# Value projection in the prologue split into bank halves, and the prologue order of the tensor, scalar and vector engines rearranged around it

A Trainium2 kernel in raw Bass, reviewed for correctness before it was run.

## The reference

~~~python
import numpy as np
import jax
import jax.numpy as jnp
def _softmax(x, axis=-1):
    return jax.nn.softmax(x, axis=axis)
def _gelu(x):
    return jax.nn.gelu(x, approximate=True)
def _silu(x):
    return jax.nn.silu(x)
def _sigmoid(x):
    return jax.nn.sigmoid(x)
def _layernorm(x, axis=-1, eps=1e-05):
    m = jnp.mean(x, axis=axis, keepdims=True)
    v = jnp.var(x, axis=axis, keepdims=True)
    return (x - m) / jnp.sqrt(v + eps)
def _scatter_add(tgt, idx, src, axis=0):
    return tgt.at[idx].add(src)
def _segment_sum(src, seg, n):
    return jax.ops.segment_sum(src, seg, n)
kernel_name = 'mk_adj_preln_d1_adj_r2_04ade3'
def setup_inputs(seed: int=0):
    np.random.seed(seed)
    _w = jnp.asarray
    def _rec_inputs():
        import jax
        import jax.numpy as jnp
        _gk = jax.random.key(seed)
        x = -0.0002928 + 1 * jax.random.normal(jax.random.fold_in(_gk, 1), (4096, 256), jnp.float32)
        _w = (1.0 + jnp.arange(4096, dtype=jnp.float32)) ** (-0.5)
        _w = _w / _w.mean()
        _pij = jnp.clip(0.000488281 * _w[:, None] * _w[None, :], 0.0, 1.0)
        _a = jax.random.uniform(jax.random.fold_in(_gk, 2), (4096, 4096)) < _pij
        _a = jnp.logical_or(_a, jnp.eye(4096, dtype=bool))
        _af = _a.astype(jnp.float32)
        _af = _af * jax.random.uniform(jax.random.fold_in(_gk, 3), (4096, 4096), jnp.float32, 0.05, 1)
        adj = _af
        return (x, adj)
    x, adj = _rec_inputs()
    def _L0_gnn_setup():
        import jax, jax.numpy as jnp
        import numpy as np
        N = 4096
        D = 256
        key = jax.random.key(seed)
        k_h, k_a, k_q, k_k, k_v = jax.random.split(key, 5)
        H = jax.random.normal(k_h, (N, D), dtype=jnp.float32)
        A = jax.random.uniform(k_a, (N, N), dtype=jnp.float32)
        W_Q = jax.random.uniform(k_q, (D, D), dtype=jnp.float32)
        W_K = jax.random.uniform(k_k, (D, D), dtype=jnp.float32)
        W_V = jax.random.uniform(k_v, (D, D), dtype=jnp.float32)
        return {'H': H, 'A': A, 'W_Q': W_Q, 'W_K': W_K, 'W_V': W_V}
    _L0_gnn_all = _L0_gnn_setup()
    _L0_gnn_in = {k: v for k, v in _L0_gnn_all.items() if k in ('W_Q', 'W_K', 'W_V')}
    del _L0_gnn_all
    return {'x': x, 'adj': adj, 'L0_gnn_W_Q': _L0_gnn_in['W_Q'], 'L0_gnn_W_K': _L0_gnn_in['W_K'], 'L0_gnn_W_V': _L0_gnn_in['W_V']}
def reference(x, adj, L0_gnn_W_Q, L0_gnn_W_K, L0_gnn_W_V):
    import jax
    import jax.numpy as jnp
    def _L0_gnn_ref(H, A, W_Q, W_K, W_V):
        import jax, jax.numpy as jnp
        import numpy as np
        N = 4096
        D = 256
        scale = 1.0 / jnp.sqrt(jnp.asarray(H.shape[1], dtype=H.dtype))
        HQ = H @ W_Q
        HK = H @ W_K
        scores = jnp.einsum('nd,md->nm', HQ, HK)
        scores = scores * A * scale
        attn = jax.nn.softmax(scores, axis=1)
        return attn @ (H @ W_V)
    h = jnp.maximum(_layernorm(x, axis=-1), 0.0)
    x = x + _L0_gnn_ref(h, adj, L0_gnn_W_Q, L0_gnn_W_K, L0_gnn_W_V)
    return x
_drawn_inputs = setup_inputs
def setup_inputs(seed=0):
    import zlib
    import numpy as np
    out = dict(_drawn_inputs(seed))
    spreads = {}
    factors = {}
    for name, (base, spread) in spreads.items():
        noise = np.random.default_rng([zlib.crc32(name.encode()), seed]).standard_normal(out[name].shape)
        drawn = base * np.exp(spread * noise) if base else spread * noise
        out[name] = jnp.asarray(drawn.astype(out[name].dtype))
    for name, factor in factors.items():
        out[name] = (out[name] * factor).astype(out[name].dtype)
    return out
~~~

## The kernel before

This version passed the check below.

~~~python
from contextlib import ExitStack
import concourse.bass as bass
from concourse import mybir
F32 = mybir.dt.float32
F16 = mybir.dt.float16
U32 = mybir.dt.uint32
ALU = mybir.AluOpType
ACT = mybir.ActivationFunctionType
AX_X = mybir.AxisListType.X
AX_XY = mybir.AxisListType.XY
ABSMAX = bass.bass_isa.ReduceOp.absmax
P = 128
BANK = 512
LN_EPS = 1e-5
LOWEST = -3.4e38
TINY = 1e-30
EXPONENT_BITS = 0x7F800000
H_UP = 16.0
W_TOP = 16.0
def gnn_layer(nc, x, adj, w_q, w_k, w_v, out):
    N, D = x.shape
    DC = D // P
    TILES = N // P
    CH = N // BANK
    PAIRS = CH // 2
    PAIR = 2 * BANK
    BPP = PAIR // P
    BPC = BANK // P
    GROUPS = TILES // BPC
    ABUFS = 4
    UNROLL = 4
    LEAD = 6
    LATE_V = 2
    G_STEP = 3
    assert CH == 8 and DC == 2 and TILES % UNROLL == 0 and GROUPS == CH
    x_tiles = x.rearrange("(t p) d -> t p d", p=P)
    adj_tiles = adj.rearrange("(t p) m -> t p m", p=P)
    x_groups = x.rearrange("(g b p) d -> g p b d", p=P, b=BPC)
    ctx = ExitStack()
    with ctx:
        def sb(name, shape, dt=F32):
            return ctx.enter_context(nc.sbuf_tensor(name, shape, dt))
        def sem(name):
            return ctx.enter_context(nc.semaphore(name))
        ident = sb("ident", [P, P])
        ln_eps = sb("ln_eps", [P, 1])
        w_in = sb("w_in", [P, 3, DC, D])
        wq_t = sb("wq_t", [P, DC, D])
        wk_t = sb("wk_t", [P, DC, D])
        m_raw = sb("m_raw", [P, DC, D])
        w_max = sb("w_max", [P, 2])
        w_gmax = sb("w_gmax", [P, 2])
        w_floor = sb("w_floor", [P, 2])
        w_pow = sb("w_pow", [P, 2])
        w_inv = sb("w_inv", [P, 2])
        w_up = sb("w_up", [P, 2])
        exp_scale = sb("exp_scale", [P, 1])
        neg_exp_scale = sb("neg_exp_scale", [P, 1])
        v_scale = sb("v_scale", [P, 1])
        m_hi = sb("m_hi", [P, DC, D], F16)
        m_lo = sb("m_lo", [P, DC, D], F16)
        wv_hi = sb("wv_hi", [P, DC, D], F16)
        wv_lo = sb("wv_lo", [P, DC, D], F16)
        bn = sb("bn", [P, TILES, 6])
        mean_var = sb("mean_var", [P, TILES, 2])
        std = sb("std", [P, TILES, 1])
        rstd = sb("rstd", [P, TILES, 1])
        neg_mean = sb("neg_mean", [P, TILES, 1])
        table_warm = sb("table_warm", [P, 2])
        ht_hi = sb("ht_hi", [P, DC, N], F16)
        ht_lo = sb("ht_lo", [P, DC, N], F16)
        v_hl = sb("v_hl", [P, TILES, 2 * D], F16)
        g_hi = sb("g_hi", [P, 2, DC, P], F16)
        g_lo = sb("g_lo", [P, 2, DC, P], F16)
        prob = sb("prob", [P, ABUFS, N])
        p_max = sb("p_max", [P, 2, PAIRS])
        exp_bias = sb("exp_bias", [P, 2])
        p_sum = sb("p_sum", [P, 2, PAIRS])
        p_tot = sb("p_tot", [P, 2])
        p_inv = sb("p_inv", [P, 2])
        o_scale = sb("o_scale", [P, 2])
        parts = sb("parts", [P, PAIRS, 2, PAIR], F16)
        parts_t = sb("parts_t", [P, PAIRS, 2, BPP, P], F16)
        x_out = sb("x_out", [P, 2, D])
        x_rows = prob[:, 2:4, :].rearrange("p a (g b d) -> p (a g) b d", b=BPC, d=D)
        ps_s = ctx.enter_context(nc.psum_tensor("ps_s", [P, 2, PAIR], F32))
        ps_g = ctx.enter_context(nc.psum_tensor("ps_g", [P, 2, BANK], F32))
        ps_o = ctx.enter_context(nc.psum_tensor("ps_o", [P, 2, BANK], F32))
        w_loaded = [sem(f"w_loaded{n}") for n in range(3)]
        x_loaded = [sem(f"x_loaded{g}") for g in range(GROUPS)]
        adj_loaded = [sem(f"adj_loaded{b}") for b in range(ABUFS)]
        res_loaded = [sem(f"res_loaded{b}") for b in range(2)]
        stored = sem("stored")
        ident_zero = sem("ident_zero")
        ident_ready = sem("ident_ready")
        eps_ready = sem("eps_ready")
        w_transposed = sem("w_transposed")
        wq_t_ready = sem("wq_t_ready")
        wk_t_ready = sem("wk_t_ready")
        m_product = sem("m_product")
        m_raw_ready = sem("m_raw_ready")
        w_max_ready = sem("w_max_ready")
        w_gmax_ready = sem("w_gmax_ready")
        w_chain = sem("w_chain")
        w_up_ready = sem("w_up_ready")
        w_hi_ready = sem("w_hi_ready")
        w_lo_ready = sem("w_lo_ready")
        bn_done = sem("bn_done")
        var_ready = sem("var_ready")
        std_ready = sem("std_ready")
        rstd_ready = sem("rstd_ready")
        norm_ready = sem("norm_ready")
        ht_full = sem("ht_full")
        ht_hi_done = sem("ht_hi_done")
        ht_lo_done = sem("ht_lo_done")
        v_full = sem("v_full")
        v_hi_done = sem("v_hi_done")
        v_lo_done = sem("v_lo_done")
        g_full = sem("g_full")
        g_hi_done = sem("g_hi_done")
        g_lo_done = sem("g_lo_done")
        score_full = sem("score_full")
        scaled = sem("scaled")
        bias_ready = sem("bias_ready")
        exp_done = sem("exp_done")
        high_done = sem("high_done")
        low_done = sem("low_done")
        turned = [sem(f"turned{q}") for q in range(PAIRS)]
        weighed = sem("weighed")
        o_chain = sem("o_chain")
        out_ready = sem("out_ready")
        waited_dve = sem("waited_dve")
        waited_sp = sem("waited_sp")
        block = ctx.enter_context(nc.Block())
        def lin(i, per, k):
            return i * per + k
        def main_turns(eng, body):
            with eng.Fori(0, TILES // UNROLL - 1) as i:
                for j in range(UNROLL):
                    body(i, j, False)
            for j in range(UNROLL):
                body(TILES // UNROLL - 1, j, True)
        def there(j, last):
            return not last or j < UNROLL
        @block.sync
        def _(sp):
            sp.dma_start(x_rows[:, 0], x_groups[0]).then_inc(x_loaded[0], 16)
            for n, w in enumerate((w_v, w_q, w_k)):
                sp.dma_start(w_in[:, n, :, :], w.rearrange("(c p) n -> p c n", p=P)).then_inc(w_loaded[n], 16)
            for g in range(1, GROUPS):
                sp.dma_start(x_rows[:, g], x_groups[g]).then_inc(x_loaded[g], 16)
                if g == 3:
                    sp.dma_start(prob[:, 0, :], adj_tiles[0]).then_inc(adj_loaded[0], 16)
            sp.dma_start(prob[:, 1, :], adj_tiles[1]).then_inc(adj_loaded[1], 16)
            for t in range(2):
                sp.dma_start(x_out[:, t, :], x_tiles[t]).then_inc(res_loaded[t], 16)
            for b in (2, 3):
                sp.wait_ge(ht_full, (b - 1) * GROUPS // 2)
                sp.dma_start(prob[:, b, :], adj_tiles[b]).then_inc(adj_loaded[b], 16)
            def await_count(semaphore, count):
                sp.wait_ge(semaphore, count)
                if not isinstance(count, int):
                    sp.sem_inc(waited_sp, 1)
            def transpose_pair(i, j, q):
                await_count(low_done, lin(i, UNROLL * PAIRS, PAIRS * j + q + 1))
                if not (isinstance(i, int) and UNROLL * i + j == 0):
                    await_count(weighed, lin(i, UNROLL * PAIRS, PAIRS * (j - 1) + q + 1))
                sp.dma_start_transpose(parts_t[:, q].rearrange("p h b n -> p (h b) n"),
                                       parts[:, q].rearrange("p h m -> p (h m)")).then_inc(turned[q], 16)
            def load_adj(i, j):
                row = (UNROLL * i + j) * P
                sp.dma_start(prob[:, j % ABUFS, :], adj[bass.ds(row, P), :]).then_inc(adj_loaded[j % ABUFS], 16)
            for q in range(PAIRS):
                transpose_pair(0, 0, q)
            def tile_turn(i, j, last):
                if not last:
                    load_adj(i, j + ABUFS)
                if there(j + 1, last):
                    for q in range(PAIRS):
                        transpose_pair(i, j + 1, q)
                t = UNROLL * i + j
                await_count(out_ready, lin(i, UNROLL, j + 1))
                sp.dma_start(out[bass.ds(t * P, P), :], x_out[:, j % 2, :]).then_inc(stored, 16)
                await_count(stored, lin(i, 16 * UNROLL, 16 * (j + 1)))
                if there(j + 2, last):
                    sp.dma_start(x_out[:, j % 2, :], x[bass.ds((t + 2) * P, P), :]
                                 ).then_inc(res_loaded[j % 2], 16)
            main_turns(sp, tile_turn)
        @block.gpsimd
        def _(pool):
            nc.gpsimd.memset(ln_eps[:], LN_EPS / H_UP ** 2).then_inc(eps_ready, 1)
            nc.gpsimd.memset(ident[:], 0.0).then_inc(ident_zero, 1)
            pool.wait_ge(ident_zero, 1)
            nc.gpsimd.affine_select(out=ident[:], in_=ident[:], compare_op=ALU.not_equal, fill=1.0, base=0,
                                    pattern=[[-1, P]], channel_multiplier=1).then_inc(ident_ready, 1)
            for n in range(2):
                pool.wait_ge(w_max_ready, n + 1)
                nc.gpsimd.partition_all_reduce(w_gmax[:, n:n + 1], w_max[:, n:n + 1], P, ABSMAX
                                               ).then_inc(w_gmax_ready, 1)
        @block.tensor
        def _(pe):
            pe.wait_ge(ident_ready, 1)
            for n in range(2):
                pe.wait_ge(w_loaded[n + 1], 16)
                for k in range(DC):
                    for c in range(DC):
                        last = nc.tensor.transpose(ps_o[:, n, k * D + c * P:k * D + (c + 1) * P],
                                                   w_in[:, n + 1, c, k * P:(k + 1) * P], ident[:])
            last.then_inc(w_transposed, 1)
            def weight_product():
                pe.wait_ge(wq_t_ready, 1)
                pe.wait_ge(wk_t_ready, 1)
                for c in range(DC):
                    for k in range(DC):
                        last = nc.tensor.matmul(ps_s[:, 0, c * D:(c + 1) * D], wq_t[:, k, c * P:(c + 1) * P],
                                                wk_t[:, k, :], start=(k == 0), stop=(k == DC - 1))
                last.then_inc(m_product, 1)
            def transpose_h(g):
                pe.wait_ge(norm_ready, g + 1)
                if g > 0:
                    pe.wait_ge(ht_lo_done, g)
                for d in range(DC):
                    for b in range(BPC):
                        last = nc.tensor.transpose(ps_g[:, d, b * P:(b + 1) * P],
                                                   x_rows[:, g, b, d * P:(d + 1) * P], ident[:])
                last.then_inc(ht_full, 1)
            def project_v(g):
                pe.wait_ge(ht_lo_done, g + 1)
                if g > 0:
                    pe.wait_ge(v_lo_done, g)
                for b in range(BPC):
                    dst = ps_o[:, b // 2, (b % 2) * D:(b % 2 + 1) * D]
                    rows = slice((g * BPC + b) * P, (g * BPC + b + 1) * P)
                    for d in range(DC):
                        for n, (h, w) in enumerate(((ht_hi, wv_hi), (ht_hi, wv_lo), (ht_lo, wv_hi))):
                            last = nc.tensor.matmul(dst, h[:, d, rows], w[:, d, :],
                                                    start=(d == 0 and n == 0), stop=(d == DC - 1 and n == 2))
                last.then_inc(v_full, 1)
            def g_tile(i, j, bank):
                col = (UNROLL * i + j) * P
                for e in range(DC):
                    for d in range(DC):
                        for n, (m, h) in enumerate(((m_hi, ht_hi), (m_hi, ht_lo), (m_lo, ht_hi))):
                            last = nc.tensor.matmul(bank[:, e * P:(e + 1) * P], m[:, d, e * P:(e + 1) * P],
                                                    h[:, d, bass.ds(col, P)],
                                                    start=(d == 0 and n == 0), stop=(d == DC - 1 and n == 2))
                last.then_inc(g_full, 1)
            def score_chunk(i, j, s):
                if s % 2 == 0 and not (isinstance(i, int) and UNROLL * i + j == 0 and s < 4):
                    pe.wait_ge(scaled, lin(i, UNROLL * PAIRS, PAIRS * j + s // 2 - 1))
                if s == 0:
                    pe.wait_ge(g_lo_done, lin(i, UNROLL, j + 1))
                b = j % 2
                dst = ps_s[:, (s // 2) % 2, (s % 2) * BANK:(s % 2 + 1) * BANK]
                cols = slice(s * BANK, (s + 1) * BANK)
                for d in range(DC):
                    for n, (g, h) in enumerate(((g_hi, ht_hi), (g_hi, ht_lo), (g_lo, ht_hi))):
                        last = nc.tensor.matmul(dst, g[:, b, d, :], h[:, d, cols],
                                                start=(d == 0 and n == 0), stop=(d == DC - 1 and n == 2))
                if s % 2 == 1:
                    last.then_inc(score_full, 1)
            def weigh_values(i, j, s):
                q = s // 2
                if s % 2 == 0:
                    pe.wait_ge(turned[q], lin(i, 16 * UNROLL, 16 * (j + 1)))
                for b in range(BPC):
                    m = s * BPC + b
                    col = (s % 2) * BPC + b
                    nc.tensor.matmul(ps_o[:, j % 2, :], parts_t[:, q, 0, col, :], v_hl[:, m, :],
                                     start=(m == 0), stop=False)
                    last = nc.tensor.matmul(ps_o[:, j % 2, 0:D], parts_t[:, q, 1, col, :],
                                            v_hl[:, m, 0:D], start=False, stop=(m == TILES - 1))
                if s % 2 == 1:
                    last.then_inc(weighed, 1)
            transpose_h(0)
            weight_product()
            transpose_h(1)
            pe.wait_ge(w_lo_ready, 1)
            project_v(0)
            pe.wait_ge(w_lo_ready, 2)
            g_tile(0, 0, ps_s[:, 1, :])
            for g in range(GROUPS):
                pe.wait_ge(ht_lo_done, g + 1)
                score_chunk(0, 0, g)
                if g + 2 < GROUPS:
                    transpose_h(g + 2)
                if g + 1 < GROUPS - LATE_V:
                    project_v(g + 1)
            g_tile(0, 1, ps_g[:, 1, :])
            g_tile(0, 2, ps_g[:, 0, :])
            for s in range(LEAD):
                if s % 2 == 0 and s // 2 < LATE_V:
                    project_v(GROUPS - LATE_V + s // 2)
                score_chunk(0, 1, s)
            pe.wait_ge(v_lo_done, GROUPS)
            def tile_turn(i, j, last):
                for r in range(CH):
                    if r < CH - LEAD:
                        if there(j + 1, last):
                            score_chunk(i, j + 1, r + LEAD)
                    elif there(j + 2, last):
                        score_chunk(i, j + 2, r + LEAD - CH)
                    if r == G_STEP and there(j + 3, last):
                        g_tile(i, j + 3, ps_g[:, (j + 3) % 2, :])
                    weigh_values(i, j, r)
            main_turns(pe, tile_turn)
        @block.scalar
        def _(act):
            def std_of(g):
                act.wait_ge(var_ready, g + 1)
                tiles = slice(g * BPC, (g + 1) * BPC)
                nc.scalar.activation(std[:, tiles], mean_var[:, tiles, 1:2], ACT.Sqrt, bias=ln_eps[:, 0:1],
                                     scale=1.0 / H_UP ** 2).then_inc(std_ready, 1)
            def normalise(g):
                act.wait_ge(rstd_ready, 2 * (g + 1))
                for b in range(BPC):
                    t = g * BPC + b
                    last = nc.scalar.activation(x_rows[:, g, b, :], x_rows[:, g, b, :], ACT.Identity,
                                                bias=neg_mean[:, t, :], scale=rstd[:, t, :])
                last.then_inc(norm_ready, 1)
            def high_weights(n, raw, hi):
                act.wait_ge(w_up_ready, n + 1)
                nc.scalar.mul(hi[:], raw, w_up[:, n:n + 1]).then_inc(w_hi_ready, 1)
            def h_high(g):
                act.wait_ge(ht_full, g + 1)
                nc.scalar.activation(ht_hi[:, :, g * BANK:(g + 1) * BANK], ps_g[:, :, :],
                                     ACT.Relu).then_inc(ht_hi_done, 1)
            def v_high(g):
                act.wait_ge(v_full, g + 1)
                nc.scalar.copy(v_hl[:, g * BPC:(g + 1) * BPC, 0:D],
                               ps_o[:, :, :].rearrange("p a (b d) -> p (a b) d", d=D)).then_inc(v_hi_done, 1)
            def g_high(i, j, bank):
                act.wait_ge(g_full, lin(i, UNROLL, j + 1))
                nc.scalar.copy(g_hi[:, j % 2], bank[:, 0:D].rearrange("p (e n) -> p e n", e=DC)
                               ).then_inc(g_hi_done, 1)
            act.wait_ge(eps_ready, 1)
            nc.scalar.activation(table_warm[:, 0:1], ln_eps[:], ACT.Sqrt)
            std_of(0)
            normalise(0)
            act.wait_ge(w_transposed, 1)
            nc.scalar.copy(wq_t[:].rearrange("p a b -> p (a b)"), ps_o[:, 0, :]).then_inc(wq_t_ready, 1)
            std_of(1)
            high_weights(0, w_in[:, 0], wv_hi)
            h_high(0)
            normalise(1)
            act.wait_ge(m_product, 1)
            nc.scalar.copy(m_raw[:].rearrange("p a b -> p (a b)"), ps_s[:, 0, 0:2 * D]).then_inc(m_raw_ready, 1)
            std_of(2)
            h_high(1)
            high_weights(1, m_raw[:], m_hi)
            v_high(0)
            g_high(0, 0, ps_s[:, 1, :])
            normalise(2)
            for g in range(GROUPS):
                if 0 < g < GROUPS - LATE_V:
                    v_high(g)
                if g + 3 < GROUPS:
                    std_of(g + 3)
                if g + 2 < GROUPS:
                    h_high(g + 2)
                if g + 3 < GROUPS:
                    normalise(g + 3)
                if g == GROUPS - 3:
                    nc.scalar.activation(table_warm[:, 1:2], ln_eps[:], ACT.Exp)
            g_high(0, 1, ps_g[:, 1, :])
            g_high(0, 2, ps_g[:, 0, :])
            def bias_of(i, j):
                act.wait_ge(scaled, lin(i, UNROLL * PAIRS, PAIRS * (j + 1)))
                nc.scalar.mul(exp_bias[:, j % 2:j % 2 + 1], p_max[:, j % 2, PAIRS - 1:PAIRS],
                              neg_exp_scale[:, 0:1]).then_inc(bias_ready, 1)
                act.wait_ge(bias_ready, lin(i, UNROLL, j + 1))
            def exp_pair(i, j, q):
                v = prob[:, j % ABUFS, q * PAIR:(q + 1) * PAIR]
                nc.scalar.activation(v, v, ACT.Exp, bias=exp_bias[:, j % 2:j % 2 + 1], scale=exp_scale[:, 0:1],
                                     accum_out=p_sum[:, j % 2, q:q + 1]).then_inc(exp_done, 1)
            def high_parts(i, j, q):
                if not (isinstance(i, int) and UNROLL * i + j == 0):
                    act.wait_ge(turned[q], lin(i, 16 * UNROLL, 16 * j))
                act.wait_ge(exp_done, lin(i, UNROLL * PAIRS, PAIRS * j + q + 1))
                nc.scalar.copy(parts[:, q, 0, :], prob[:, j % ABUFS, q * PAIR:(q + 1) * PAIR]
                               ).then_inc(high_done, 1)
            def exponentials(i, j, between):
                bias_of(i, j)
                for q in range(PAIRS):
                    exp_pair(i, j, q)
                    high_parts(i, j, q)
                    between(q)
            def late_v_high(q):
                if q < LATE_V:
                    v_high(GROUPS - LATE_V + q)
            exponentials(0, 0, late_v_high)
            def tile_turn(i, j, last):
                def g_next(q):
                    if q == 1 and there(j + 3, last):
                        g_high(i, j + 3, ps_g[:, (j + 3) % 2, :])
                if there(j + 1, last):
                    exponentials(i, j + 1, g_next)
            main_turns(act, tile_turn)
        @block.vector
        def _(dve):
            def stats(g):
                dve.wait_ge(x_loaded[g], 16)
                for b in range(BPC):
                    nc.vector.bn_stats(bn[:, g * BPC + b, :], x_rows[:, g, b, :]).then_inc(bn_done, 1)
                for b in range(BPC):
                    t = g * BPC + b
                    dve.wait_ge(bn_done, t + 1)
                    last = nc.vector.bn_aggr(mean_var[:, t, :], bn[:, t, :])
                last.then_inc(var_ready, 1)
            def rstd_of(g):
                dve.wait_ge(std_ready, g + 1)
                tiles = slice(g * BPC, (g + 1) * BPC)
                nc.vector.reciprocal(rstd[:, tiles], std[:, tiles]).then_inc(rstd_ready, 1)
                dve.wait_ge(rstd_ready, 2 * g + 1)
                nc.vector.scalar_tensor_tensor(out=neg_mean[:, tiles], in0=mean_var[:, tiles, 0:1], scalar=-1.0,
                                               in1=rstd[:, tiles], op0=ALU.mult,
                                               op1=ALU.mult).then_inc(rstd_ready, 1)
            def h_low(g):
                dve.wait_ge(ht_hi_done, g + 1)
                cols = slice(g * BANK, (g + 1) * BANK)
                nc.vector.scalar_tensor_tensor(out=ht_lo[:, :, cols], in0=ps_g[:, :, :], scalar=0.0,
                                               in1=ht_hi[:, :, cols], op0=ALU.max,
                                               op1=ALU.subtract).then_inc(ht_lo_done, 1)
            def v_low(g):
                dve.wait_ge(v_hi_done, g + 1)
                tiles = slice(g * BPC, (g + 1) * BPC)
                nc.vector.tensor_tensor(v_hl[:, tiles, D:2 * D],
                                        ps_o[:, :, :].rearrange("p a (b d) -> p (a b) d", d=D),
                                        v_hl[:, tiles, 0:D], ALU.subtract).then_inc(v_lo_done, 1)
            def g_low(i, j, bank):
                dve.wait_ge(g_hi_done, lin(i, UNROLL, j + 1))
                nc.vector.tensor_tensor(g_lo[:, j % 2], bank[:, 0:D].rearrange("p (e n) -> p e n", e=DC),
                                        g_hi[:, j % 2], ALU.subtract).then_inc(g_lo_done, 1)
            def stand_alone():
                dve.sem_inc(waited_dve, 1)
            def scale_pair(i, j, q):
                if q == 0:
                    dve.wait_ge(adj_loaded[j % ABUFS], lin(i, 16, 16 * (j // ABUFS + 1)))
                    start = LOWEST
                else:
                    dve.wait_ge(scaled, lin(i, UNROLL * PAIRS, PAIRS * j + q))
                    start = p_max[:, j % 2, q - 1:q]
                dve.wait_ge(score_full, lin(i, UNROLL * PAIRS, PAIRS * j + q + 1))
                if not isinstance(i, int):
                    stand_alone()
                v = prob[:, j % ABUFS, q * PAIR:(q + 1) * PAIR]
                nc.vector.tensor_tensor_reduce(out=v, in0=ps_s[:, q % 2, :], in1=v, scale=1.0, scalar=start,
                                               op0=ALU.mult, op1=ALU.max,
                                               accum_out=p_max[:, j % 2, q:q + 1]).then_inc(scaled, 1)
            def low_parts(i, j, q):
                dve.wait_ge(high_done, lin(i, UNROLL * PAIRS, PAIRS * j + q + 1))
                nc.vector.tensor_tensor(parts[:, q, 1, :], prob[:, j % ABUFS, q * PAIR:(q + 1) * PAIR],
                                        parts[:, q, 0, :], ALU.subtract).then_inc(low_done, 1)
            def largest(n, raw):
                nc.vector.tensor_reduce(w_max[:, n:n + 1], raw, AX_XY, ALU.max, apply_absolute_value=True
                                        ).then_inc(w_max_ready, 1)
            def weight_scale(n):
                at = slice(n, n + 1)
                dve.wait_ge(w_gmax_ready, n + 1)
                nc.vector.tensor_scalar_max(w_floor[:, at], w_gmax[:, at], TINY).then_inc(w_chain, 1)
                dve.wait_ge(w_chain, 3 * n + 1)
                nc.vector.tensor_scalar(w_pow[:, at].bitcast(U32), w_floor[:, at].bitcast(U32), EXPONENT_BITS,
                                        None, ALU.bitwise_and).then_inc(w_chain, 1)
                dve.wait_ge(w_chain, 3 * n + 2)
                nc.vector.reciprocal(w_inv[:, at], w_pow[:, at]).then_inc(w_chain, 1)
                dve.wait_ge(w_chain, 3 * n + 3)
                nc.vector.tensor_scalar(w_up[:, at], w_inv[:, at], W_TOP / 2, None, ALU.mult
                                        ).then_inc(w_up_ready, 1)
            def low_weights(n, raw, hi, lo):
                dve.wait_ge(w_hi_ready, n + 1)
                nc.vector.scalar_tensor_tensor(out=lo[:], in0=raw, scalar=w_up[:, n:n + 1], in1=hi[:],
                                               op0=ALU.mult, op1=ALU.subtract).then_inc(w_lo_ready, 1)
            stats(0)
            dve.wait_ge(w_loaded[0], 16)
            largest(0, w_in[:, 0])
            rstd_of(0)
            dve.wait_ge(w_transposed, 1)
            nc.vector.tensor_copy(wk_t[:].rearrange("p a b -> p (a b)"), ps_o[:, 1, :]).then_inc(wk_t_ready, 1)
            weight_scale(0)
            nc.vector.tensor_scalar(v_scale[:], w_pow[:, 0:1], 2 / W_TOP / H_UP, None, ALU.mult)
            stats(1)
            rstd_of(1)
            low_weights(0, w_in[:, 0], wv_hi, wv_lo)
            h_low(0)
            stats(2)
            dve.wait_ge(m_raw_ready, 1)
            largest(1, m_raw[:])
            weight_scale(1)
            h_low(1)
            low_weights(1, m_raw[:], m_hi, m_lo)
            exp_unit = 2 / W_TOP / H_UP ** 2 / D ** 0.5
            nc.vector.tensor_scalar(exp_scale[:], w_pow[:, 1:2], exp_unit, None, ALU.mult)
            nc.vector.tensor_scalar(neg_exp_scale[:], w_pow[:, 1:2], -exp_unit, None, ALU.mult)
            rstd_of(2)
            v_low(0)
            g_low(0, 0, ps_s[:, 1, :])
            stats(3)
            for g in range(GROUPS):
                if 0 < g < GROUPS - LATE_V:
                    v_low(g)
                if g + 3 < GROUPS:
                    rstd_of(g + 3)
                if g + 4 < GROUPS:
                    stats(g + 4)
                if g + 2 < GROUPS:
                    h_low(g + 2)
                if g % 2 == 1:
                    scale_pair(0, 0, g // 2)
            g_low(0, 1, ps_g[:, 1, :])
            g_low(0, 2, ps_g[:, 0, :])
            def result(i, j):
                b = j % 2
                dve.wait_ge(exp_done, lin(i, UNROLL * PAIRS, PAIRS * (j + 1)))
                nc.vector.reduce_sum(p_tot[:, b:b + 1], p_sum[:, b, :], AX_X).then_inc(o_chain, 1)
                dve.wait_ge(o_chain, lin(i, 4 * UNROLL, 4 * j + 1))
                nc.vector.reciprocal(p_inv[:, b:b + 1], p_tot[:, b:b + 1]).then_inc(o_chain, 1)
                dve.wait_ge(o_chain, lin(i, 4 * UNROLL, 4 * j + 2))
                nc.vector.tensor_tensor(o_scale[:, b:b + 1], p_inv[:, b:b + 1], v_scale[:],
                                        ALU.mult).then_inc(o_chain, 1)
                dve.wait_ge(o_chain, lin(i, 4 * UNROLL, 4 * j + 3))
                dve.wait_ge(weighed, lin(i, UNROLL * PAIRS, PAIRS * (j + 1)))
                dve.wait_ge(res_loaded[b], lin(i, 16 * UNROLL // 2, 16 * (j // 2 + 1)))
                nc.vector.scalar_tensor_tensor(out=x_out[:, b, :], in0=ps_o[:, b, D:2 * D],
                                               scalar=o_scale[:, b:b + 1], in1=x_out[:, b, :], op0=ALU.mult,
                                               op1=ALU.add).then_inc(o_chain, 1)
                dve.wait_ge(o_chain, lin(i, 4 * UNROLL, 4 * j + 4))
                nc.vector.scalar_tensor_tensor(out=x_out[:, b, :], in0=ps_o[:, b, 0:D],
                                               scalar=o_scale[:, b:b + 1], in1=x_out[:, b, :], op0=ALU.mult,
                                               op1=ALU.add).then_inc(out_ready, 1)
            assert LATE_V == 2
            low_parts(0, 0, 0)
            v_low(GROUPS - 2)
            scale_pair(0, 1, 0)
            low_parts(0, 0, 1)
            v_low(GROUPS - 1)
            scale_pair(0, 1, 1)
            low_parts(0, 0, 2)
            low_parts(0, 0, 3)
            scale_pair(0, 1, 2)
            def tile_turn(i, j, last):
                if there(j + 1, last):
                    scale_pair(i, j + 1, 3)
                    low_parts(i, j + 1, 0)
                    if there(j + 2, last):
                        scale_pair(i, j + 2, 0)
                    low_parts(i, j + 1, 1)
                    if there(j + 3, last):
                        g_low(i, j + 3, ps_g[:, (j + 3) % 2, :])
                    low_parts(i, j + 1, 2)
                    low_parts(i, j + 1, 3)
                    if there(j + 2, last):
                        scale_pair(i, j + 2, 1)
                        scale_pair(i, j + 2, 2)
                result(i, j)
            main_turns(dve, tile_turn)
_INS = ["x", "adj", "L0_gnn_W_Q", "L0_gnn_W_K", "L0_gnn_W_V"]
_OUTS = [((4096, 256), "float32")]
def kernel(**inputs):
    import numpy as _np
    import concourse.bacc as _bacc
    from concourse import mybir as _mybir
    from concourse.bass_utils import run_bass_kernel_spmd as _run
    nc = _bacc.Bacc("TRN2", target_bir_lowering=False, num_devices=1)
    arrays, args = {}, []
    for name in _INS:
        a = _np.ascontiguousarray(inputs[name])
        arrays[f"in_{name}_dram"] = a
        args.append(nc.dram_tensor(f"in_{name}_dram", a.shape, _mybir.dt.from_np(a.dtype), kind="ExternalInput").ap())
    for i, (shape, dtype) in enumerate(_OUTS):
        dt = _mybir.dt.from_np(_np.dtype(dtype))
        args.append(nc.dram_tensor(f"out_{i}_dram", shape, dt, kind="ExternalOutput").ap())
    gnn_layer(nc, *args)
    r = _run(nc, [arrays], core_ids=[0])
    got = tuple(r.results[0][f"out_{i}_dram"] for i in range(len(_OUTS)))
    return got[0]
~~~

## The change

Each group of four value blocks used to be projected, rounded and corrected as one unit over both banks of `ps_o`. The change splits that unit into two halves of two blocks, one PSUM bank each, so that the tensor engine can fill one bank while the scalar and vector engines drain the other. The halves are placed on either side of the transpose of the next row group, and the scalar and vector engines drain them in the same order within the same loop trip. The aim is a prologue with fewer stalls and the same arithmetic.

~~~diff
--- before.py
+++ after.py
@@ -223,14 +223,14 @@
                     for b in range(BPC):
                         last = nc.tensor.transpose(ps_g[:, d, b * P:(b + 1) * P],
                                                    x_rows[:, g, b, d * P:(d + 1) * P], ident[:])
                 last.then_inc(ht_full, 1)
-            def project_v(g):
+            def project_v(g, half):
                 pe.wait_ge(ht_lo_done, g + 1)
                 if g > 0:
-                    pe.wait_ge(v_lo_done, g)
-                for b in range(BPC):
-                    dst = ps_o[:, b // 2, (b % 2) * D:(b % 2 + 1) * D]
+                    pe.wait_ge(v_lo_done, 2 * (g - 1) + half + 1)
+                for b in range(2 * half, 2 * half + 2):
+                    dst = ps_o[:, half, (b % 2) * D:(b % 2 + 1) * D]
                     rows = slice((g * BPC + b) * P, (g * BPC + b + 1) * P)
                     for d in range(DC):
                         for n, (h, w) in enumerate(((ht_hi, wv_hi), (ht_hi, wv_lo), (ht_lo, wv_hi))):
                             last = nc.tensor.matmul(dst, h[:, d, rows], w[:, d, :],
@@ -275,25 +275,29 @@
             transpose_h(0)
             weight_product()
             transpose_h(1)
             pe.wait_ge(w_lo_ready, 1)
-            project_v(0)
+            project_v(0, 0)
+            project_v(0, 1)
             pe.wait_ge(w_lo_ready, 2)
             g_tile(0, 0, ps_s[:, 1, :])
             for g in range(GROUPS):
                 pe.wait_ge(ht_lo_done, g + 1)
                 score_chunk(0, 0, g)
+                if g + 1 < GROUPS - LATE_V:
+                    project_v(g + 1, 0)
                 if g + 2 < GROUPS:
                     transpose_h(g + 2)
                 if g + 1 < GROUPS - LATE_V:
-                    project_v(g + 1)
+                    project_v(g + 1, 1)
             g_tile(0, 1, ps_g[:, 1, :])
             g_tile(0, 2, ps_g[:, 0, :])
             for s in range(LEAD):
                 if s % 2 == 0 and s // 2 < LATE_V:
-                    project_v(GROUPS - LATE_V + s // 2)
+                    for half in range(2):
+                        project_v(GROUPS - LATE_V + s // 2, half)
                 score_chunk(0, 1, s)
-            pe.wait_ge(v_lo_done, GROUPS)
+            pe.wait_ge(v_lo_done, 2 * GROUPS)
             def tile_turn(i, j, last):
                 for r in range(CH):
                     if r < CH - LEAD:
                         if there(j + 1, last):
@@ -324,12 +328,13 @@
             def h_high(g):
                 act.wait_ge(ht_full, g + 1)
                 nc.scalar.activation(ht_hi[:, :, g * BANK:(g + 1) * BANK], ps_g[:, :, :],
                                      ACT.Relu).then_inc(ht_hi_done, 1)
-            def v_high(g):
-                act.wait_ge(v_full, g + 1)
-                nc.scalar.copy(v_hl[:, g * BPC:(g + 1) * BPC, 0:D],
-                               ps_o[:, :, :].rearrange("p a (b d) -> p (a b) d", d=D)).then_inc(v_hi_done, 1)
+            def v_high(g, half):
+                act.wait_ge(v_full, 2 * g + half + 1)
+                blk = g * BPC + 2 * half
+                nc.scalar.copy(v_hl[:, blk:blk + 2, 0:D],
+                               ps_o[:, half, :].rearrange("p (b d) -> p b d", d=D)).then_inc(v_hi_done, 1)
             def g_high(i, j, bank):
                 act.wait_ge(g_full, lin(i, UNROLL, j + 1))
                 nc.scalar.copy(g_hi[:, j % 2], bank[:, 0:D].rearrange("p (e n) -> p e n", e=DC)
                                ).then_inc(g_hi_done, 1)
@@ -347,18 +352,21 @@
             nc.scalar.copy(m_raw[:].rearrange("p a b -> p (a b)"), ps_s[:, 0, 0:2 * D]).then_inc(m_raw_ready, 1)
             std_of(2)
             h_high(1)
             high_weights(1, m_raw[:], m_hi)
-            v_high(0)
+            v_high(0, 0)
+            v_high(0, 1)
             g_high(0, 0, ps_s[:, 1, :])
             normalise(2)
             for g in range(GROUPS):
-                if 0 < g < GROUPS - LATE_V:
-                    v_high(g)
                 if g + 3 < GROUPS:
                     std_of(g + 3)
+                if g + 1 < GROUPS - LATE_V:
+                    v_high(g + 1, 0)
                 if g + 2 < GROUPS:
                     h_high(g + 2)
+                if g + 1 < GROUPS - LATE_V:
+                    v_high(g + 1, 1)
                 if g + 3 < GROUPS:
                     normalise(g + 3)
                 if g == GROUPS - 3:
                     nc.scalar.activation(table_warm[:, 1:2], ln_eps[:], ACT.Exp)
@@ -386,9 +394,10 @@
                     high_parts(i, j, q)
                     between(q)
             def late_v_high(q):
                 if q < LATE_V:
-                    v_high(GROUPS - LATE_V + q)
+                    for half in range(2):
+                        v_high(GROUPS - LATE_V + q, half)
             exponentials(0, 0, late_v_high)
             def tile_turn(i, j, last):
                 def g_next(q):
                     if q == 1 and there(j + 3, last):
@@ -420,14 +429,14 @@
                 cols = slice(g * BANK, (g + 1) * BANK)
                 nc.vector.scalar_tensor_tensor(out=ht_lo[:, :, cols], in0=ps_g[:, :, :], scalar=0.0,
                                                in1=ht_hi[:, :, cols], op0=ALU.max,
                                                op1=ALU.subtract).then_inc(ht_lo_done, 1)
-            def v_low(g):
-                dve.wait_ge(v_hi_done, g + 1)
-                tiles = slice(g * BPC, (g + 1) * BPC)
-                nc.vector.tensor_tensor(v_hl[:, tiles, D:2 * D],
-                                        ps_o[:, :, :].rearrange("p a (b d) -> p (a b) d", d=D),
-                                        v_hl[:, tiles, 0:D], ALU.subtract).then_inc(v_lo_done, 1)
+            def v_low(g, half):
+                dve.wait_ge(v_hi_done, 2 * g + half + 1)
+                blk = g * BPC + 2 * half
+                nc.vector.tensor_tensor(v_hl[:, blk:blk + 2, D:2 * D],
+                                        ps_o[:, half, :].rearrange("p (b d) -> p b d", d=D),
+                                        v_hl[:, blk:blk + 2, 0:D], ALU.subtract).then_inc(v_lo_done, 1)
             def g_low(i, j, bank):
                 dve.wait_ge(g_hi_done, lin(i, UNROLL, j + 1))
                 nc.vector.tensor_tensor(g_lo[:, j % 2], bank[:, 0:D].rearrange("p (e n) -> p e n", e=DC),
                                         g_hi[:, j % 2], ALU.subtract).then_inc(g_lo_done, 1)
@@ -491,20 +500,23 @@
             exp_unit = 2 / W_TOP / H_UP ** 2 / D ** 0.5
             nc.vector.tensor_scalar(exp_scale[:], w_pow[:, 1:2], exp_unit, None, ALU.mult)
             nc.vector.tensor_scalar(neg_exp_scale[:], w_pow[:, 1:2], -exp_unit, None, ALU.mult)
             rstd_of(2)
-            v_low(0)
+            v_low(0, 0)
+            v_low(0, 1)
             g_low(0, 0, ps_s[:, 1, :])
             stats(3)
             for g in range(GROUPS):
-                if 0 < g < GROUPS - LATE_V:
-                    v_low(g)
                 if g + 3 < GROUPS:
                     rstd_of(g + 3)
+                if g + 1 < GROUPS - LATE_V:
+                    v_low(g + 1, 0)
+                if g + 2 < GROUPS:
+                    h_low(g + 2)
+                if g + 1 < GROUPS - LATE_V:
+                    v_low(g + 1, 1)
                 if g + 4 < GROUPS:
                     stats(g + 4)
-                if g + 2 < GROUPS:
-                    h_low(g + 2)
                 if g % 2 == 1:
                     scale_pair(0, 0, g // 2)
             g_low(0, 1, ps_g[:, 1, :])
             g_low(0, 2, ps_g[:, 0, :])
@@ -528,12 +540,14 @@
                                                scalar=o_scale[:, b:b + 1], in1=x_out[:, b, :], op0=ALU.mult,
                                                op1=ALU.add).then_inc(out_ready, 1)
             assert LATE_V == 2
             low_parts(0, 0, 0)
-            v_low(GROUPS - 2)
+            v_low(GROUPS - 2, 0)
+            v_low(GROUPS - 2, 1)
             scale_pair(0, 1, 0)
             low_parts(0, 0, 1)
-            v_low(GROUPS - 1)
+            v_low(GROUPS - 1, 0)
+            v_low(GROUPS - 1, 1)
             scale_pair(0, 1, 1)
             low_parts(0, 0, 2)
             low_parts(0, 0, 3)
             scale_pair(0, 1, 2)
~~~

## The check

The check is the build for the chip, then a run in the instruction-level simulator with its race detector on. The run must end, and the outputs must be finite and agree with the reference within bounds. The ways it can end:

A. it passes
B. a data race: two accesses to the same memory (SBUF, PSUM or DRAM) that nothing orders, a PSUM bank conflict among them
C. a semaphore race: a wait that different increments can meet, or an increment or clear that is not ordered with a wait and can change what the wait sees
D. deadlock or hang: instructions wait on each other for ever, whether the build finds the cycle, the simulator stops, or the run times out
E. NaN or inf turns up in an output or on the way
F. wrong values: finite, but they differ from the reference by more than the check allows
G. a read of memory that was never written or still holds another tile's data, or an access out of bounds
H. the build refuses the kernel: no space, an operand or instruction that the hardware rules do not allow, or a check of the builder such as low-precision accumulation
I. the chip stops the program with an error

## The review, before the run

The change touches `project_v`, `v_high`, `v_low`, the three semaphores `v_full`, `v_hi_done` and `v_lo_done`, and the prologue order on three engines. The steady loop `tile_turn` is unchanged.

**Semaphore counts.** Each half now adds one to each of the three semaphores, always in the order (0,0), (0,1), (1,0), and so on. Half (g, half) is therefore increment number 2g+half+1. `v_high` waits `v_full` at `2 * g + half + 1`, and `v_low` waits `v_hi_done` at the same number.

`project_v(g, half)` waits `v_lo_done` at `2 * (g - 1) + half + 1`, which is exactly the drain of the same bank for the previous group. Eight groups give 16 increments, and the tensor engine waits `2 * GROUPS` before the first `weigh_values`. Each semaphore is raised by one in-order engine, so no other increment can meet a wait.

**Banks of `ps_o`.** Block b goes to `ps_o[:, half, (b % 2) * D:...]` with b in {2·half, 2·half+1}, so one half is one 2 KiB bank. `ps_s` takes four banks, `ps_g` two and `ps_o` two, so the slices are bank aligned.

The tensor engine may write bank 1 while the scalar engine reads bank 0, but those are different banks. Within a bank the order is PE, `v_full`, ACT, `v_hi_done`, DVE, `v_lo_done`, PE. Group 0 has no `v_lo_done` wait. The earlier contents of `ps_o` are the weight transposes, and `weight_product` waits `wq_t_ready` and `wk_t_ready` first, so that is safe. The two accumulation groups in a bank run one after the other, so the second `start` harms nothing.

**`v_hl`.** `blk = g * BPC + 2 * half` matches the rows used by the matmuls. For g = 6, `v_low(g, 1)` may run beside `v_high(g+1, 0)`. They touch blocks 4g+2..4g+3 and 4g+4..4g+5, which are disjoint. Shapes are [128, 2, 256] on both sides.

**Deadlock, the place that deserves the least trust.** Trip g of the prologue loop, per engine:
- PE: `score_chunk(0,0,g)`, `project_v(g+1,0)`, `transpose_h(g+2)`, `project_v(g+1,1)`.
- ACT: `std_of(g+3)`, `v_high(g+1,0)`, `h_high(g+2)`, `v_high(g+1,1)`, `normalise(g+3)`.
- DVE: `rstd_of(g+3)`, `v_low(g+1,0)`, `h_low(g+2)`, `v_low(g+1,1)`, `stats(g+4)`, then `scale_pair` on odd g.

The projections of trip g need `ht_lo_done` g+2, from `h_low(g+1)`, and `v_lo_done` 2g+1 or 2g+2, from `v_low(g, ·)`. Both come from DVE trip g-1 or from before the loop. `transpose_h(g+2)` needs `normalise(g+2)`, from ACT trip g-1 or from before the loop.

`std_of(g+3)` needs `stats(g+3)`, which is DVE trip g-1 or the `stats(3)` before the loop. Moving `stats(g+4)` later in its trip is therefore harmless. `normalise(g+3)` needs `rstd_of(g+3)`, first in its DVE trip and dependent only on the first ACT step. Within a trip the three engines drain in one order, so no cycle forms.

`score_chunk(0,0,4)` waits `scaled` 1 from DVE trip 1, and chunk 6 waits 2 from trip 3. Each `scale_pair` needs a chunk that the tensor engine issues before the projections of the same trip. The condition `g + 1 < GROUPS - LATE_V` is identical on all three engines and covers groups 1 to 5.

**Late groups 6 and 7.** `project_v(6, ·)` waits 11 and 12, which DVE trip 4 supplies. `project_v(7, ·)` waits 13 and 14, which come from `v_low(6, ·)` after `low_parts(0,0,0)`. That needs only `exp_pair` and `high_parts` of pair 0, then `v_high(6, ·)`. `scale_pair(0,1,0)` needs chunk 1 of tile 1, which precedes `project_v(7, ·)`. No cycle.

**Other buffers.** Reuse of `ps_g` is still guarded by `ht_lo_done`. The `x_rows` bytes that `prob[:, 2:4]` takes over are still guarded by `ht_full` 4 and 8, whose chain includes the stats and normalise reads.

**Numerics and build.** The products, their order and the dtypes are unchanged. Every call site has the new argument. No tensor or semaphore is added.

Chances: A 94%, B 2%, C 0.5%, D 2%, E 0.2%, F 0.6%, G 0.2%, H 0.4%, I 0.1%.

Forecast: A

## The result

The version passed the check.

## Why

The pass shows that the build, the simulator, the race detector and the comparison raised nothing. What orders each place has to be read from the code, because no variant with a part left out was run.

**Refilling a bank of `ps_o`.** This place carries the most risk, since a bank is now refilled while the other is still being drained. `pe.wait_ge(v_lo_done, 2 * (g - 1) + half + 1)` names the drain of the same bank for the group before. For group 1 the waits are 1 and 2, and `v_low(0, 0)` and `v_low(0, 1)` raise exactly these. Had the old `pe.wait_ge(v_lo_done, g)` stayed, `project_v(2, 1)` would have waited for 2 only. It could then overwrite bank 1 while `v_low(1, 1)` still reads it, which is a race (not run).

**The drain of one half.** PE raises `v_full`, ACT waits for it at `2 * g + half + 1` and raises `v_hi_done`, and DVE waits for that with the same number. These counts identify a half only because all three engines take halves in the order (0,0), (0,1), (1,0). If ACT took (g,1) first, increment 2g+1 of `v_hi_done` would stand for the wrong half, and `v_low(g, 0)` could read high parts not yet written (not run).

**Position of the halves in the trip.** In prologue trip g the waits of PE name work of earlier trips or of the code before the loop:
- The projections need `ht_lo_done` g+2 from `h_low(g+1)`, and `v_lo_done` 2g+1 and 2g+2 from `v_low(g, ·)`.
- `transpose_h(g + 2)` needs `normalise(g+2)`.
- The even chunks 4 and 6 need `scaled` 1 and 2, raised in DVE trips 1 and 3.

PE therefore never waits for an ACT or DVE product of its own trip, and ACT and DVE can follow it. Between ACT and DVE, `std_of(g+3)` comes first on ACT and `rstd_of(g+3)` first on DVE, so `normalise(g+3)` gets its input. `stats(g+4)` is first needed by `std_of(g+4)` in the next trip, so moving it later in its trip is harmless.

**Late groups.** `project_v(7, ·)` waits for 13 and 14, raised by `v_low(6, ·)`. That follows `low_parts(0, 0, 0)`, which needs the first exponential of tile 0, and so `scaled` 4 through `bias_of`. The last of those four comes from `scale_pair(0, 0, 3)` in DVE trip 7, whose chunks PE has already issued. The chain closes without a loop.

**Handing `ps_o` to the weighted sum.** Eight groups give 16 increments, and `pe.wait_ge(v_lo_done, 2 * GROUPS)` waits for all of them. With the old 8 that line would have covered nothing new, since `project_v(7, 1)` has already waited for 14.

**Indices.** `blk = g * BPC + 2 * half` covers blocks 4g to 4g+3 exactly once. With `half` in place of `2 * half`, block 4g+3 would never be written, and `weigh_values` would read it (not run).

**Numerics.** Each block keeps its six products in the same order, with the same `start` and `stop`, so rounding is unchanged.

The evidence does not settle whether the prologue became faster, since no timing is shown.

## On a chip

No chip run or timing is shown. "PSUM — Partial Sum Buffer" of the Trainium skill states that accesses by two engines to different banks run clean, while two engines on one bank and quadrant collide even when both only read. The code keeps ACT and DVE apart within a bank of `ps_o` by `v_hi_done` for one half, and by `v_lo_done` and `v_full` from one group to the next. Whether the finer interleaving saves time remains open.

## The review in hindsight

The forecast was right. The deciding step was the trip table in the deadlock section, together with "Both come from DVE trip g-1 or from before the loop", which shows that PE's projections wait only for older work. The exact match of `2 * (g - 1) + half + 1` to the drain of the same bank closed the race question for the refill of a bank.

Two sentences argue less well than the rest. "Within a trip the three engines drain in one order, so no cycle forms" gives the weaker reason. The review's own table shows that PE waits for nothing that ACT or DVE makes in the same trip, and that is what excludes a cycle through PE within a trip.

For group 7, "That needs only `exp_pair` and `high_parts` of pair 0" leaves out `bias_of(0, 0)`, which waits for `scaled` 4. That count comes from DVE trip 7 and is met, so the conclusion stands, but the chain was one link longer than stated.

## What to carry to other kernels

When a unit of work guarded by counting semaphores is split and each part adds one to them, every wait on those semaphores must be renumbered, the one final wait included, and each engine must take the parts in the order that the waits on its counts assume, since a count says only how many parts are done. When parts move within a loop trip, list for each engine what every wait needs and in which trip it is raised; if one engine waits only for earlier trips, no cycle within a trip can pass through it, but waits that reach across trips still have to be checked. Check the first and last items apart, because they often sit outside the loop and depend on other chains.
